# A change to a kernel

A Trainium2 kernel in raw Bass. Each change is traced through the code before it is run; then its result is given, and at the end why.

## The inputs

From the reference program:

~~~python
kernel_name = 'mk_prb_d1_jaxref_r8_d39e0a'
_drawn_inputs = setup_inputs
def setup_inputs(seed: int=0):
    np.random.seed(seed)
    _w = jnp.asarray
    def _L0_attn_setup():
        import jax, jax.numpy as jnp
        import numpy as np
        NUM_BUCKETS = 63
        def _rp_bucket(N):
            rel = jnp.arange(N)[None, :] - jnp.arange(N)[:, None]
            half = NUM_BUCKETS // 2
            return (jnp.clip(rel, -half, half) + half).astype(jnp.int32)
        key = jax.random.key(seed)
        ks = jax.random.split(key, 7)
        B, N, C, H = (4, 128, 128, 16)
        hd = C // H
        g = lambda k, shp, sc: jax.random.normal(k, shp, jnp.float32) * sc
        return {'x': g(ks[0], (B, N, C), 1.0), 'w_qkv': g(ks[1], (3 * C, C), C ** (-0.5)), 'w_proj': g(ks[2], (C, C), C ** (-0.5)), 'b_proj': jnp.zeros((C,), jnp.float32), 'rpe_q_table': g(ks[3], (H, hd, NUM_BUCKETS), 0.02), 'rpe_k_table': g(ks[4], (H, hd, NUM_BUCKETS), 0.02), 'rpe_v_table': g(ks[5], (H, NUM_BUCKETS, hd), 0.02)}
    _L0_attn_in = _L0_attn_setup()
    def _L0_ffn_setup():
        import jax, jax.numpy as jnp
        import numpy as np
        E = 64
        K = 6
        CAP = 64
        ROUTE_SCALE = 1.0
        key = jax.random.key(seed)
        ks = jax.random.split(key, 9)
        B, S, D, I = (2, 128, 128, 88)
        SI = 2 * I
        s = 0.02
        return {'x': jax.random.normal(ks[0], (B, S, D), jnp.float32), 'gate_w': jax.random.normal(ks[1], (E, D), jnp.float32) * s, 'gate_b': jnp.zeros((E,), jnp.float32), 'w1': jax.random.normal(ks[2], (E, I, D), jnp.float32) * s, 'w2': jax.random.normal(ks[3], (E, D, I), jnp.float32) * s, 'w3': jax.random.normal(ks[4], (E, I, D), jnp.float32) * s, 'ws1': jax.random.normal(ks[5], (SI, D), jnp.float32) * s, 'ws2': jax.random.normal(ks[6], (D, SI), jnp.float32) * s, 'ws3': jax.random.normal(ks[7], (SI, D), jnp.float32) * s}
    _L0_ffn_in = _L0_ffn_setup()
    _d = {'L0_attn_x': _L0_attn_in['x'], 'L0_attn_w_qkv': _L0_attn_in['w_qkv'], 'L0_attn_w_proj': _L0_attn_in['w_proj'], 'L0_attn_b_proj': _L0_attn_in['b_proj'], 'L0_attn_rpe_q_table': _L0_attn_in['rpe_q_table'], 'L0_attn_rpe_k_table': _L0_attn_in['rpe_k_table'], 'L0_attn_rpe_v_table': _L0_attn_in['rpe_v_table'], 'L0_ffn_gate_w': _L0_ffn_in['gate_w'], 'L0_ffn_gate_b': _L0_ffn_in['gate_b'], 'L0_ffn_w1': _L0_ffn_in['w1'], 'L0_ffn_w2': _L0_ffn_in['w2'], 'L0_ffn_w3': _L0_ffn_in['w3'], 'L0_ffn_ws1': _L0_ffn_in['ws1'], 'L0_ffn_ws2': _L0_ffn_in['ws2'], 'L0_ffn_ws3': _L0_ffn_in['ws3']}
    _x0 = _d['L0_attn_x']
    _d['L0_attn_x'] = jax.random.normal(jax.random.fold_in(jax.random.key(seed), 1), (4, 1024, 128), dtype=_x0.dtype)
    del _x0
    return _d
def setup_inputs(seed=0):
    import zlib
    import numpy as np
    out = dict(_drawn_inputs(seed))
    spreads = {'L0_attn_b_proj': (0.0, 0.367), 'L0_ffn_gate_b': (0.0, 0.8)}
    factors = {'L0_attn_rpe_q_table': 39.96,
     'L0_attn_rpe_k_table': 64.0,
     'L0_attn_rpe_v_table': 16.493,
     'L0_ffn_gate_w': 8.0,
     'L0_ffn_w1': 8.0,
     'L0_ffn_w2': 8.0,
     'L0_ffn_w3': 8.0,
     'L0_ffn_ws1': 8.0,
     'L0_ffn_ws2': 8.0,
     'L0_ffn_ws3': 8.0}
    for name, (base, spread) in spreads.items():
        noise = np.random.default_rng([zlib.crc32(name.encode()), seed]).standard_normal(out[name].shape)
        drawn = base * np.exp(spread * noise) if base else spread * noise
        out[name] = jnp.asarray(drawn.astype(out[name].dtype))
    for name, factor in factors.items():
        out[name] = (out[name] * factor).astype(out[name].dtype)
    return out
~~~

## The kernel

This version passes the check below. Parts that the changes do not touch are left out, as marked.

~~~python
import concourse.bass as bass
from concourse import mybir
from contextlib import ExitStack
class Sig:
    def __init__(self, sem):
        self.sem = sem
        self.n = 0
class Line:
    def __init__(self):
        self.q = []
        self.seen = {}
    def do(self, f, sig=None, by=1):
# ... lines 13 to 16 left out
        self.q.append(lambda e: f(e).then_inc(sig.sem, by))
        return sig, sig.n
    def dma(self, sig, out, in_):
        return self.do(lambda e: e.dma_start(out, in_), sig, 16)
    def wait(self, sig, n=None):
        n = sig.n if n is None else n
        if n and n > self.seen.get(id(sig), 0):
            self.seen[id(sig)] = n
            self.q.append(lambda e: e.wait_ge(sig.sem, n))
    def after(self, *tokens):
        for t in tokens:
            if t is not None:
                self.wait(*t)
# ... lines 30 to 34 left out
        self.arena, self.at, self.end = arena, start, start + cols
    def carve(self, cols, dt=mybir.dt.float32):
        n = (cols + 1) // 2 if dt is mybir.dt.bfloat16 else cols
        n = (n + 7) // 8 * 8
        v = self.arena[:, self.at:self.at + n]
        self.at += n
        assert self.at <= self.end, (self.at, self.end)
        return (v if dt is mybir.dt.float32 else v.bitcast(dt))[:, 0:cols]
# ... lines 43 to 47 left out
def fused_block(nc, x, w_qkvT, w_qk, w_projT, b_proj, rk, rq, rv, rvL, rvR, gate_wT, gate_b,
# ... lines 49 to 55 left out
    T, NB, H, B = 4096, 32, 16, 4
# ... lines 57 to 61 left out
    EPS = 1e-5
    NEG = -3.0e38
# ... lines 64 to 72 left out
    Vd = scratch("Vd", [H, 128, NB * 8], fp32)
# ... lines 74 to 79 left out
    TX = T + 64
    XNd = scratch("XNd", [TX, 128], fp32)
    Wd = scratch("Wd", [TX * 64, 1], fp32)
# ... lines 83 to 85 left out
    with ctx:
        def sig(name):
            return Sig(ctx.enter_context(nc.semaphore(name)))
        arena = ctx.enter_context(nc.sbuf_tensor("arena", [128, 51 * 1024], fp32))
        psum = ctx.enter_context(nc.psum_tensor("psum", [128, 4096], fp32))
        bank = lambda i: psum[:, 512 * i:512 * i + 512]
        psB, psA = psum[:, 0:1024], [bank(2), bank(3), bank(4)]
        PE, ACTL, DVE, POOL, SP = Line(), Line(), Line(), Line(), Line()
# ... lines 94 to 97 left out
        pool = lambda f: POOL.do(f, oPOOL)
        ev = {}
        whole = Area(arena, 0, 51 * 1024)
        carve = whole.carve
        ident = carve(128)
        wproj = carve(128)
        Sidx = carve(NB * 8, i32).rearrange("p (n k) -> p n k", k=8)
        tokid = carve(NB, i32)
        identb = carve(128, bf16)
        tvl = carve(256).rearrange("p (a n) -> p a n", a=2)
        mx = [carve(48).rearrange("p (n c) -> p n c", c=6) for _ in range(2)]
# ... lines 109 to 112 left out
        dump = [carve(192) for _ in range(2)]
        PVs = [carve(256) for _ in range(2)]
        Vs = carve(NB * 8)
        TK = [carve(3 * 128, bf16).rearrange("p (a n) -> p a n", a=3) for _ in range(2)]
# ... lines 117 to 120 left out
        KLR = [aKLR.carve(2048, bf16).rearrange("p (a n) -> p a n", a=2) for _ in range(3)]
        QS = [aKLR.carve(T, bf16), None]
        K0 = [aKLR.carve(T + 64, bf16), None]
        NSL = 24
# ... lines 125 to 131 stand in the diff
        WB = [aWB.carve(32 * 192).rearrange("p (n c) -> p n c", c=192), None]
        aR1 = whole.area(2048 + 2080)
        QS[1] = aR1.carve(T, bf16)
        K0[1] = aR1.carve(T + 64, bf16)
        aR2 = whole.area(32 * 192)
# ... lines 137 to 143 stand in the diff
        XB = aR3.carve(256)
        W13 = [aR3.carve(704) for _ in range(2)]
        W2 = [aR3.carve(512).rearrange("p (e n) -> p e n", e=4) for _ in range(2)]
        EX = aR3.carve(256)
        HG = aR3.carve(256)
        GG = aR3.carve(256)
        YO = [aR3.carve(512).rearrange("p (e n) -> p e n", e=4) for _ in range(2)]
        Tg = aR3.carve(32, i32)
        Ts = aR3.carve(64, i32)
        Wi = aR3.carve(64, i32)
        ie = aR3.carve(64, i32)
        Wt = aR3.carve(64)
        def again(a, cols):
            start = a.end - cols
            return Area(arena, start, cols)
# ... lines 159 to 165 stand in the diff
        gb = r2.carve(64)
        bp = r2.carve(128)
        n3 = aR3.end - (aR2.end)
        r3 = again(aR3, n3)
        XN = r3.carve(T).rearrange("p (n c) -> p n c", c=128)
        stats = r3.carve(NB * 6).rearrange("p (n c) -> p n c", c=6)
        mv = r3.carve(NB * 2).rearrange("p (n c) -> p n c", c=2)
        rstd = r3.carve(NB)
        eps = r3.carve(1)
        wqkv = r3.carve(384)
        wnat = r3.carve(256).rearrange("p (a n) -> p a n", a=2)
        WF = r3.carve(1024).rearrange("p (a g n) -> p a g n", a=2, g=4)
# ... lines 178 to 180 left out
        tr = r3.carve(2 * 63).rearrange("p (a n) -> p a n", a=2)
        tp = r3.carve(6 * 63, bf16).rearrange("p (a n) -> p a n", a=6)
        tpad = r3.carve(6 * 127, bf16).rearrange("p (a n) -> p a n", a=6)
        VS = again(aDS, T).carve(T).rearrange("p (h n d) -> p h n d", h=H, d=8)
        PC = [Area(arena, aWB.end - 6144 + 3072 * i, 3072).carve(12 * 512, bf16)
              .rearrange("p (t a n) -> p t a n", t=4, a=3) for i in range(2)]
        Rs = again(aP, 3072).carve(4 * 512).rearrange("p (a n) -> p a n", a=4)
        rvs = Area(arena, aP.end - 1024, 1024).carve(63 * 8)
        r0 = again(aWB, 6144)
        T0s = r0.carve(255 * 8)
# ... lines 191 to 197 stand in the diff
        Cp = q3.carve(2048, bf16).rearrange("p (n c) -> p n c", c=64)
        Z = SB.rearrange("p n c -> p (n c)")[:, 0:2048].rearrange("p (n c) -> p n c", c=64)
        KP = RB.rearrange("p n c -> p (n c)")[:, 0:2048].rearrange("p (n c) -> p n c", c=64)
        M8 = q3.carve(256).rearrange("p (n c) -> p n c", c=8)
        Z8 = q3.carve(256).rearrange("p (n c) -> p n c", c=8)
        bad = q3.carve(256).rearrange("p (n c) -> p n c", c=8)
        gm = q3.carve(NB)
        gs = q3.carve(NB)
        e1 = q3.carve(64, i32)
        e1f = q3.carve(64)
        trib = q3.carve(128, bf16)
        oneb = q3.carve(128, bf16)
        trif = q3.carve(128)
        zrow = q3.carve(128)
        sinit = q3.carve(128, i32)
        dX = [sig(f"dma_x{i}") for i in range(8)]
        dIn = [sig(f"dma_in{i}") for i in range(3)]
# ... lines 215 to 252 stand in the diff
            for i in range(4):
                n = 4 * c + i
                t = pe(lambda e, n=n, i=i: e.matmul(bank(5)[:, 128 * i:128 * i + 128], XT[:, 128 * n:128 * n + 128],
                                                    wqkv[:, 256:384], start=True, stop=True, skip_group_check=True))
            ev["pv", c] = t
        def values_out(c):
# ... lines 259 to 278 stand in the diff
            SP.dma(dC, QS[b][72:108, :].rearrange("p (r n) -> p r n", r=4), four(cst[0], 72, 108))
            for lo, hi in ((48, 72), (96, 111)):
                SP.dma(dC, K0[b][lo:hi, 32:32 + T].rearrange("p (r n) -> p r n", r=4), four(cst[1], lo, hi))
            ev["const", b] = SP.dma(dC, TK[b][48:96, :, 0:127],
                                    cst[4, 48:96, 384:768].rearrange("p (a n) -> p a n", a=3)[:, :, 0:127])
        def operand_edges(b):
            POOL.after(ev.get("xtused") if b else None)
            pool(lambda e: e.memset(K0[b][:, 0:32], 0.0))
            ev["edge", b] = pool(lambda e: e.memset(K0[b][:, 32 + T:64 + T], 0.0))
        spare = [(bank(5 + i), sig(f"spare{i}_taken")) for i in range(3)]
        order = [0, 1, 2]
        def next_spare(keep=False):
            i = order.pop(0)
# ... lines 292 to 294 left out
            PE.wait(free)
            return (i, o, free) if keep else (o, free)
        def spares_taken():
            return [(g, g.n) for _, g in spare]
# ... lines 299 to 311 left out
        def rows_of(d, h, first, reps, step, c):
            return bass.AP(tensor=d.tensor, offset=(8 * h * 3 + first) * T + c.start,
                           ap=[[step * T, reps], [3 * T, 8], [1, c.stop - c.start]])
        def load_head(h, b0, b1):
            b = h % 2
            SP.after(ev.get(("B", 32 * (h - 2) + 8 * b1 - 1)), ev.get(("A", 32 * (h - 2) + 8 * b1 - 1)))
            c = slice(1024 * b0, 1024 * b1)
            k = slice(32 + c.start, 32 + c.stop)
# ... lines 320 to 326 stand in the diff
            for r, first, reps in ((0, 0, 3), (3, 0, 2), (5, 0, 1)):
                SP.dma(dK0[b], K0[b][8 * r:8 * r + 8 * reps, k], rows_of(KPd, h, first, reps, 1, c))
            ev["head", h] = SP.dma(dK0[b], K0[b][72:96, k], KFd[8 * h:8 * h + 8, :, c].rearrange("r a n -> (r a) n"))
            ev["headQ", h] = dQS[b], dQS[b].n
        def load_values(h):
            b = h % 2
            SP.after(ev.get(("VB", h - 1)))
            t = SP.dma(dVs, Vs, Vd[h])
            DVE.after(t, ev.get(("PV", 32 * (h - 1) - 1)), ev["ones", b])
            for a in range(2):
                ev["VB", h] = dve(lambda e, a=a: e.tensor_tensor(
                    VB[b][:, a, :, 0:8], Vs.rearrange("p (n d) -> p n d", d=8),
                    tvl[:, a, 8 * h:8 * h + 8].unsqueeze(1).to_broadcast([128, NB, 8]), ALU.add))
        def load_tables(h):
            b = h % 2
            SP.after(ev.get(("OTAB", h - 2)))
            for t, lo, n, w in ((T0d, 0, 128, 255), (TLd, 128, 32, 159), (TRd, 160, 32, 159)):
                src = bass.AP(tensor=t.tensor, offset=h * w * 8, ap=[[8, 128], [1, 8 * n]])
                ev["TT", h] = SP.dma(dTT[b], TT[b][:, lo:lo + n, :].rearrange("p u d -> p (u d)"), src)
        def load_klr(u):
            h, b = divmod(u, 4)
            s, k0 = u % 3, K0[h % 2]
            SP.after(ev.get(("B", 8 * (u - 2) - 1)), ev.get(("A", 8 * (u - 2) - 1)), ev["head", h])
            c = slice(32 + 1024 * b, 32 + 1024 * b + 1024)
            SP.dma(dKLR[s], KLR[s][0:48, :, :], k0[0:48, c].unsqueeze(1).to_broadcast([48, 2, 1024]))
            for a in range(2):
                ev["KLR", u] = SP.dma(dKLR[s], KLR[s][96:108, a, :], k0[72 + 12 * a:84 + 12 * a, c])
        def load_dw(u):
            h, b = divmod(u, 4)
            s = u % 3
            SP.after(ev.get(("B", 8 * (u - 2) - 1)), ev.get(("Af", 16 * (u - 2) - 1)), ev["DWo", h], ev["zero", s])
            for g in range(4):
                v = DWb[32 * g:32 * g + 32, 8 * s * 288:(8 * s + 8) * 288].rearrange("p (n c) -> p n c", c=288)
                src = DWd[h].rearrange("(b n g) (s c) -> b g s n c", b=4, n=8, s=32)[b, g]
                ev["DW", u] = SP.dma(dDW[s], v[:, :, 96 + 32 * g:192 + 32 * g], src)
        def dw_expand(h):
            DVE.after((dTQ, dTQ.n), ev.get(("DWq", h - 1)))
            p = TQ[0:48, 0:96].ap
            src = bass.AP(tensor=TQ.tensor, offset=TQ.offset, ap=[list(p[0])[:1] + [48], [1, 32], [1, 96]])
            ev["TQx", h] = dve(lambda e: e.tensor_copy(TQx[0:48, :, :], src))
        def dw_q(h, s0, ns):
            b = h % 2
            PE.after(ev["head", h], ev["headQ", h], ev["TQx", h], ev["const", b])
# ... lines 370 to 378 left out
        def dw_k(h, k):
            b = h % 2
            PE.wait(dTK[b])
# ... lines 382 to 400 left out
        def otab(h, c):
# ... lines 402 to 407 left out
            for kk in range(2):
                k = 2 * c + kk
                for part in range(2):
                    if part == 1 and not (k < 2 or k > 5):
                        continue
                    for tau in range(4):
# ... lines 414 to 430 left out
                        st = first[tau]
# ... lines 432 to 573 left out
        def dispatch():
# ... lines 575 to 581 left out
            POOL.wait(dSc)
# ... lines 583 to 585 left out
            POOL.wait(dTb)
# ... lines 587 to 631 left out
                def f(c=c):
                    DVE.after(x3)
                    t = dve(lambda e: e.reciprocal(EX[0:88, 64 * c:64 * c + 64], EX[0:88, 64 * c:64 * c + 64]))
                    if c == 3:
                        DVE.after(t, gg, ev.get(("E3", q - 1)))
                        ev["HG", q] = dve(lambda e: e.tensor_tensor(HG[0:88, :], GG[0:88, :], EX[0:88, :], ALU.mult))
                dve_later.append(f)
        def moe3(q):
# ... lines 640 to 649 left out
            for i in range(4):
                POOL.wait(dYa)
                ev["Y", q] = POOL.do(lambda e, i=i: e.indirect_dma_start(
                    out=Yd, out_offset=ix(ap=Ts[0:64, 4 * q + i:4 * q + i + 1], axis=0), in_=YO[q % 2][0:64, i, :],
                    in_offset=None, bounds_check=TX - 1, oob_is_err=True, compute_op=ALU.add), dYa, 16)
        def shared(c, a):
            xs = slice(512 * c, 512 * c + 512)
            PE.after(ev["xt", c], (dIn[2], dIn[2].n))
            o, free = next_spare()
            t = pe(lambda e: e.matmul(o[0:88, :], ws13[:, 88 * a:88 * a + 88], XT[:, xs], start=True, stop=True))
            ACTL.after(t, ev.get(("z", c - 2)))
            s = ACTL.do(lambda e: e.activation(HT[c % 2][0:88, a, :], o[0:88, :], ACT.Silu), free)
            o2, free2 = next_spare()
            t = pe(lambda e: e.matmul(o2[0:88, :], ws13[:, 176 + 88 * a:264 + 88 * a], XT[:, xs], start=True, stop=True))
            ev["xtused"] = t
            DVE.after(s, t)
            ev["ht", c, a] = DVE.do(lambda e: e.tensor_tensor(HT[c % 2][0:88, a, :], o2[0:88, :], HT[c % 2][0:88, a, :], ALU.mult), free2)
        def shared_out(c):
            PE.after(ev["ht", c, 0], ev["ht", c, 1])
            o, free = next_spare()
            for i in range(4):
                for a in range(2):
                    t = pe(lambda e, i=i, a=a: e.matmul(o[:, 128 * i:128 * i + 128], HT[c % 2][0:88, a, 128 * i:128 * i + 128],
# ... lines 673 to 675 left out
            ev["y", c] = DVE.do(lambda e: e.tensor_tensor(
                X[:, 4 * c:4 * c + 4, :], o.rearrange("p (n c) -> p n c", c=128), X[:, 4 * c:4 * c + 4, :], ALU.add), free)
        def gate(i):
            PE.after(ev["xt", 2 * i + 1], (dIn[2], dIn[2].n))
            o, free = next_spare()
            for k in range(8):
# ... lines 682 to 728 stand in the diff
            r = slice(8 * g, 8 * g + 8)
            pe(lambda e: e.matmul(o, trib, Mk[:, r, :].rearrange("p n c -> p (n c)"), start=True, stop=False))
            t = pe(lambda e: e.matmul(o, oneb, Cp[:, r, :].rearrange("p n c -> p (n c)"), start=False, stop=True))
            b3 = o.rearrange("p (n c) -> p n c", c=64)
            DVE.after(t, ev["chain"])
# ... lines 734 to 743 stand in the diff
                    chain(lambda e: e.tensor_scalar(bad[:, :, :], Z8[:, :, :], 0.0, 1.0e6, op0=ALU.is_equal, op1=ALU.mult))
                    chain(lambda e: e.scalar_tensor_tensor(out=Sidx[:, :, :], in0=Z8[:, :, :], scalar=-1.0, in1=bad[:, :, :],
                                                           op0=ALU.add, op1=ALU.add))
                    ev["routed"] = ev["chain"]
            dve_later.append(later)
        xv = x.rearrange("(n p) c -> p n c", p=128)
        SP.dma(dX[0], X[:, 0:4, :], xv[:, 0:4, :])
        for k, o, i in ((0, mk, cmask), (0, tab[:, 0, :], rk), (0, tab[:, 1, :], rq),
                        (0, wnat[:, :, :], w_qk.rearrange("(a p) c -> p a c", p=128)), (0, wqkv, w_qkvT)):
            SP.dma(dIn[k], o, i)
        for i in range(1, 8):
            SP.dma(dX[i], X[:, 4 * i:4 * i + 4, :], xv[:, 4 * i:4 * i + 4, :])
        for k, o, i in ((1, rvs[0:16, :], rv),
                        (2, wg, gate_wT), (2, gb, gate_b.to_broadcast([128, 64])),
                        (2, bp, b_proj.to_broadcast([128, 128])),
                        (2, ws13[:, 0:176], ws1T), (2, ws13[:, 176:352], ws3T),
                        (2, ws2[0:88, 0, :], ws2T[0:88, :]), (2, ws2[0:88, 1, :], ws2T[88:176, :]),
                        (2, tvl[:, 0, :], rvL.to_broadcast([128, 128])), (2, tvl[:, 1, :], rvR.to_broadcast([128, 128])),
                        (2, wproj, w_projT)):
            SP.dma(dIn[k], o, i)
        SP.dma(dC, TQx[48:72, :, :], cst[4, 48:72, 0:96].unsqueeze(1).to_broadcast([24, 32, 96]))
# ... lines 765 to 768 left out
        POOL.after(pool(lambda e: e.memset(ident, 0.0)))
        tIdent = pool(lambda e: e.affine_select(out=ident, in_=ident, pattern=[[-1, 128]],
                                                compare_op=ALU.not_equal, fill=1.0, base=0, channel_multiplier=1))
        for i in range(4):
# ... lines 773 to 779 stand in the diff
        ev["identb"] = dve(lambda e: e.tensor_copy(identb, ident))
        tEps = dve(lambda e: e.memset(eps, EPS))
        POOL.wait(dIn[0])
        tq = pool(lambda e: e.tensor_scalar(tab[:, 1, :], tab[:, 1, :], SCALE, 0.0, op0=ALU.mult, op1=ALU.add))
        ev["tab"] = tq
        POOL.after(tq)
        POOL.after(pool(lambda e: e.tensor_copy(tp[:, 0:2, :], tab[:, :, :])))
        POOL.after(pool(lambda e: e.tensor_tensor(tr[:, :, :], tab[:, :, :], tp[:, 0:2, :], ALU.subtract)))
        POOL.after(pool(lambda e: e.tensor_copy(tp[:, 2:4, :], tr[:, :, :])))
        POOL.after(pool(lambda e: e.tensor_tensor(tp[:, 4:6, :], tr[:, :, :], tp[:, 2:4, :], ALU.subtract)))
# ... lines 790 to 797 stand in the diff
        mkv = mk.rearrange("p (g h s q) -> p g h s q", g=4, h=16, s=2)
        for a in range(2):
            fv = FAB[:, a].rearrange("p g (h s q) -> p g h s q", h=16, s=2)
            for s in range(2):
                col = (0, 62)[s] if a == 0 else (62, 0)[s]
                for g in range(4):
# ... lines 804 to 851 stand in the diff
        pool(lambda e: e.iota(sinit[0:32, :], pattern=[[0, 2], [1, 64]], base=T, channel_multiplier=0))
        t = pool(lambda e: e.memset(zrow, 0.0))
        SP.after(t)
        SP.dma(dInit, SLd.rearrange("(a p) o -> a (p o)", p=128), sinit[0:32, :])
        SP.dma(dInit, XNd[T:TX, :], zrow[0:64, :])
        SP.dma(dInit, Wd[T * 64:TX * 64, :].rearrange("(p n) o -> p (n o)", n=64), zrow[0:64, 0:64])
        ev["init"] = SP.dma(dInit, Yd[T:TX, :], zrow[0:64, :])
        t = pool(lambda e: e.iota(e1, pattern=[[64, 64]], base=1, channel_multiplier=0))
        POOL.after(t)
        pool(lambda e: e.tensor_copy(e1f, e1))
        pool(lambda e: e.memset(oneb, 1.0))
        POOL.after(pool(lambda e: e.memset(trif, 1.0)))
# ... lines 864 to 899 stand in the diff
        POOL.after(t)
        rv3 = rvs[0:16, :].rearrange("p (n d) -> p n d", d=8)
        t0, tl, trr = (v[0:16, :].rearrange("p (n d) -> p n d", d=8) for v in (T0s, TLs, TRs))
        for o, i, z, n in ((t0[:, 96:159, :], rv3, 0, 63), (t0[:, 159:255, :], rv3[:, 62:63, :].to_broadcast([16, 96, 8]), 0, 96),
                           (tl[:, 128:159, :], rv3[:, 0:31, :], 0, 31), (trr[:, 0:31, :], rv3[:, 32:63, :], 62, 31)):
            t = pool(lambda e, o=o, i=i, z=z, n=n: e.tensor_tensor(o, i, rv3[:, z:z + 1, :].to_broadcast([16, n, 8]), ALU.subtract))
        SP.after(t)
        for o, i in ((T0d, T0s), (TLd, TLs), (TRd, TRs)):
            ev["bands"] = SP.dma(dTab, o, i[0:16, :])
# ... lines 909 to 911 left out
        for n in range(-LAG, NT_ + 2):
            na = n + LAG
            b_on, a_on = 0 <= n < NT_, na < NT_
            h, st = divmod(n, 32)
            if n == 0:
                ACTL.after(ev["bands"])
            for half in range(2):
# ... lines 919 to 922 left out
                if dve_later and half == 0:
                    dve_later.pop(0)()
            if na % 8 == 4 and na // 8 + 1 < NU:
                load_klr(na // 8 + 1)
                load_dw(na // 8 + 1)
# ... lines 928 to 934 stand in the diff
                    load_head(h + 2, 0, 3)
                if st == 0 and h + 1 < H:
                    load_head(h + 1, 3, 4)
            if 0 <= n - 1 < NT_:
                pv(n - 1)
            if na % 8 == 1 and 1 <= na // 8 <= NU:
                m_rows(na // 8 - 1)
            if n < 0:
# ... lines 943 to 955 stand in the diff
                    dw_expand(h + 1)
                if st == 3:
                    pend = dw_tasks(h + 1)
                if pend:
# ... lines 960 to 969 stand in the diff
                moe.pop(0)()
        load_tables(H - 1)
        for c in range(4):
            otab(H - 1, c)
        for f in moe:
            f()
            while dve_later:
                dve_later.pop(0)()
        carve = Area(arena, keep_at, 51 * 1024 - keep_at).carve
        ON = carve(T).rearrange("p (b g n) -> p b g n", b=4, g=4)
        RSm = carve(T).rearrange("p (b g n) -> p b g n", b=4, g=4)
        O2 = carve(T).rearrange("p (z n) -> p z n", z=16)
        XO = carve(T).rearrange("p (b n g s) -> p b n g s", b=4, n=8, g=4)
        YR = carve(T).rearrange("p (n c) -> p n c", c=128)
        OU = carve(T).rearrange("p (n c) -> p n c", c=128)
# ... lines 985 to 988 left out
        PE.after(*spares_taken(), ev["P", NT_ - 1], ev["Af", 2 * NT_ - 1])
        for b in range(4):
            for g in range(4):
                SP.dma(dFin[0], ON[:, b, g, :], PVd[:, b, 32 * g:32 * g + 8, :])
                SP.dma(dFin[0], RSm[:, b, g, :], PVd[:, b, 32 * g + 8:32 * g + 9, :].to_broadcast([16, 8, 256]))
        for z in range(16):
            tau, p = divmod(z, 4)
            r0 = 32 * tau + 8 * (3 - p)
            SP.dma(dFin[1], O2[:, z, :], OTd[:, r0:r0 + 8, 256 * p:256 * p + 256])
        SP.dma(dFin[2], YR[:, :, :], Yd[0:T, :].rearrange("(n p) c -> p n c", p=128))
        sFi, sPr, dOut = sig("final_dve"), sig("pe_out"), sig("dma_out")
        DVE.wait(dFin[0])
        DVE.wait(dFin[1])
        for b in range(4):
# ... lines 1003 to 1007 left out
            DVE.wait(sFi)
# ... lines 1009 to 1014 left out
        PE.wait(dIn[2])
        for k in range(8):
            if k % 2 == 0:
                PE.wait(sFi, ev["XO", k // 2])
# ... lines 1019 to 1022 left out
            DVE.wait(sPr, k + 1)
            DVE.wait(dFin[2])
            DVE.do(lambda e, k=k: e.tensor_tensor(OU[:, 4 * k:4 * k + 4, :], bank(k).rearrange("p (n c) -> p n c", c=128),
                                                  YR[:, 4 * k:4 * k + 4, :], ALU.add), sFi)
            SP.wait(sFi)
            SP.dma(dOut, out.rearrange("(n p) c -> p n c", p=128)[:, 4 * k:4 * k + 4, :], OU[:, 4 * k:4 * k + 4, :])
        SP.wait(dOut)
        block = ctx.enter_context(nc.Block())
        @block.sync
        def _(e):
            SP.emit(e)
        @block.scalar
        def _(e):
            ACTL.emit(e)
        @block.vector
        def _(e):
            DVE.emit(e)
        @block.gpsimd
        def _(e):
            POOL.emit(e)
        @block.tensor
        def _(e):
            PE.emit(e)
def _constants():
# ... lines 1047 to 1068 left out
    mask = ((p // 8) == ((q // 8) % 16)) & ((q % 4) == (q // 128))
    return c, mask.astype(np.float32)
def arrays_of(inputs, np, bf16):
    def f(name):
        return np.asarray(inputs["L0_" + name])
    def t(a):
        return np.ascontiguousarray(np.swapaxes(a, -1, -2))
    c, mask = _constants()
# ... lines 1077 to 1110 left out
~~~

## The check

Each version is built for the chip and then run in the instruction-level simulator with its race detector on. The run must end, and the outputs must be finite and agree with the reference within bounds. A version can fail by a data race, a semaphore race, a deadlock, NaN or inf, wrong values, a read of memory that it has not written, or a refusal by the build. The simulator fills memory that was never written with NaN and refuses most reads of bytes that still belong to an earlier tile. The race detector takes semaphore waits and drains, with what follows from them, as order. Queue order serves between TensorE's matmuls and transposes, except in the row-tile case below; on another engine it does not order a compute instruction's write after an earlier compute instruction's read, whatever the distance. It also counts as data races, when nothing orders them, two engines on one PSUM bank and 32-partition quadrant, reads included; two matmuls from different row tiles of one tiling mode into one bank and quadrant; and two Pool instructions in which different Q7 cores both read or both write the same 16 partitions, the cores being counted from each operand's start partition. A wait on an engine's compute instruction covers its earlier compute instructions. Most reads of SBUF or PSUM bytes last written under another tensor's name are refused, padding included.

## Change 1, to the kernel above

~~~diff
--- before.py
+++ after.py
@@ -125,7 +125,7 @@
         aDS = whole.area(3072 + NSL * 288 + 96)
         DS = aDS.carve(3072)
         DWb = aDS.carve(NSL * 288 + 96)
-        VB = [carve(2 * NB * 9).rearrange("p (a n c) -> p a n c", a=2, c=9), None]
+        VB = [carve(2 * NB * 9).rearrange("p (a n c) -> p a n c", a=2, c=9) for _ in range(2)]
         aP = whole.area(3072)
         P = [aP.carve(1024) for _ in range(3)]
         aWB = whole.area(32 * 192)
@@ -137,7 +137,6 @@
         WB[1] = aR2.carve(32 * 192).rearrange("p (n c) -> p n c", c=192)
         aR3 = whole.area(51 * 1024 - whole.at)
         TT = [aR3.carve(192 * 8).rearrange("p (u d) -> p u d", d=8) for _ in range(2)]
-        VB[1] = aR3.carve(2 * NB * 9).rearrange("p (a n c) -> p a n c", a=2, c=9)
         OTs = aR3.carve(1024)
         NG = 16
         XG = [aR3.carve(256).rearrange("p (a c) -> p a c", a=2) for _ in range(2)]
@@ -159,7 +158,7 @@
         XT = again(aR1, 4128).carve(T)
         r2 = again(aR2, 6144)
         X = r2.carve(T).rearrange("p (n c) -> p n c", c=128)
-        HT = [a.carve(1024).rearrange("p (a n) -> p a n", a=2) for a in (r2, again(aP, 3072))]
+        HT = [a.carve(1024).rearrange("p (a n) -> p a n", a=2) for a in (r2, again(aWB, 6144))]
         ws13 = r2.carve(352)
         ws2 = r2.carve(256).rearrange("p (a n) -> p a n", a=2)
         wg = r2.carve(64)
@@ -191,7 +190,8 @@
         TLs = r0.carve(159 * 8)
         TRs = r0.carve(159 * 8)
         q3 = again(aR3, n3)
-        LG = q3.carve(2048).rearrange("p (n c) -> p n c", c=64)
+        LG = again(aP, 3072).carve(2048).rearrange("p (n c) -> p n c", c=64)
+        SC = q3.carve(2048).rearrange("p (n c) -> p n c", c=64)
         SB = q3.carve(NB * 66).rearrange("p (n c) -> p n c", c=66)
         RB = q3.carve(NB * 66).rearrange("p (n c) -> p n c", c=66)
         Mk = q3.carve(2048, bf16).rearrange("p (n c) -> p n c", c=64)
@@ -215,38 +215,47 @@
         dPc = [sig(f"dma_pieces{i}") for i in range(2)]
         dVo, dXN, dTab = sig("dma_v_out"), sig("dma_xn_out"), sig("dma_tables_out")
         dC, dW, dInit, dY0 = sig("dma_constant_rows"), sig("dma_w_out"), sig("dma_init"), sig("dma_y_init")
-        def stats_of(c):
-            DVE.wait(dX[c])
-            for n in range(4 * c, 4 * c + 4):
+        def stats_of(*tiles):
+            DVE.wait(dX[tiles[0] // 4])
+            for n in tiles:
                 t = dve(lambda e, n=n: e.bn_stats(out=stats[:, n, :], in_=X[:, n, :]))
             DVE.after(t)
-            for n in range(4 * c, 4 * c + 4):
-                t = dve(lambda e, n=n: e.bn_aggr(out=mv[:, n, :], in_=stats[:, n, :]))
-            ACTL.after(t, tEps)
+            for n in tiles:
+                ev["mv"] = dve(lambda e, n=n: e.bn_aggr(out=mv[:, n, :], in_=stats[:, n, :]))
+        def deviation(c):
+            ACTL.after(ev["mv"], tEps)
             ev["sd", c] = act(lambda e: e.activation(rstd[:, 4 * c:4 * c + 4], mv[:, 4 * c:4 * c + 4, 1], ACT.Sqrt, bias=eps))
-        def norm(c):
-            DVE.after(ev["sd", c])
-            DVE.after(dve(lambda e: e.reciprocal(rstd[:, 4 * c:4 * c + 4], rstd[:, 4 * c:4 * c + 4])))
-            for n in range(4 * c, 4 * c + 4):
+        def norm(*tiles):
+            c = tiles[0] // 4
+            if tiles[0] % 4 == 0:
+                DVE.after(ev["sd", c])
+                ev["rs", c] = dve(lambda e: e.reciprocal(rstd[:, 4 * c:4 * c + 4], rstd[:, 4 * c:4 * c + 4]))
+            DVE.after(ev["rs", c])
+            for n in tiles:
                 ev["xn", c] = dve(lambda e, n=n: e.tensor_scalar(XN[:, n, :], X[:, n, :], mv[:, n, 0:1], rstd[:, n:n + 1],
                                                                  op0=ALU.subtract, op1=ALU.mult))
         def transposes(c):
             PE.after(tIdent, tPs, ev["xn", c], ev.get(("xt", c - 1)))
             for i in range(4):
                 t = pe(lambda e, i=i: e.transpose(bank(0)[:, 128 * i:128 * i + 128], XN[:, 4 * c + i, :], ident))
-            ACTL.after(t)
+            ev["tr", c] = t
+        def transposed(c):
+            ACTL.after(ev["tr", c])
             ev["xt", c] = act(lambda e: e.activation(XT[:, 512 * c:512 * c + 512], bank(0), ACT.Copy))
-        def product(c, t):
-            PE.after(ev["xt", c], ev.get(("r", c - 1, t)))
+        bank_of = lambda k: bank((1, 2, 3, 4, 6, 7)[k % 6])
+        def product(k):
+            c, t = divmod(k, 4)
+            PE.after(ev["xt", c], ev.get(("r", k - 6)))
+            o = bank_of(k)
             if t < 2:
-                ev["pr", c, t] = pe(lambda e: e.matmul(bank(1 + t), wqkv[:, 128 * t:128 * t + 128],
-                                                       XT[:, 512 * c:512 * c + 512], start=True, stop=True))
+                ev["pr", k] = pe(lambda e: e.matmul(o, wqkv[:, 128 * t:128 * t + 128], XT[:, 512 * c:512 * c + 512],
+                                                    start=True, stop=True))
                 return
             PE.after(ev["wf", t - 2])
             by = lambda v: v.rearrange("p (k g s) -> p g k s", g=4, s=32)
             for g in range(4):
-                ev["pr", c, t] = pe(lambda e, g=g: e.matmul(
-                    by(bank(1 + t))[:, g], WF[:, t - 2, g, :], by(XT[:, 512 * c:512 * c + 512])[:, g],
+                ev["pr", k] = pe(lambda e, g=g: e.matmul(
+                    by(o)[:, g], WF[:, t - 2, g, :], by(XT[:, 512 * c:512 * c + 512])[:, g],
                     start=True, stop=True, skip_group_check=True))
         def values(c):
             PE.after(ev.get(("v", c - 1)))
@@ -259,20 +268,21 @@
             ACTL.after(ev["pv", c])
             ev["v", c] = act(lambda e: e.activation(VS[:, :, 4 * c:4 * c + 4, :].rearrange("p h n d -> p n h d"),
                                                     bank(5).rearrange("p (n h d) -> p n h d", n=4, h=16), ACT.Copy))
-        def first_piece(c, t):
-            ACTL.after(ev["pr", c, t])
+        def first_piece(k):
+            c, t = divmod(k, 4)
+            ACTL.after(ev["pr", k])
             if c >= 2:
                 ACTL.wait(dPc[c % 2], 64 * (c // 2))
-            p = act(lambda e: e.activation(PC[c % 2][:, t, 0, :], bank(1 + t), ACT.Copy))
-            DVE.after(p, ev.get(("p3", c - 1, t)))
-            ev["r", c, t] = dve(lambda e: e.tensor_tensor(Rs[:, t, :], bank(1 + t), PC[c % 2][:, t, 0, :], ALU.subtract))
-        def other_pieces(c, t):
-            ACTL.after(ev["r", c, t])
+            p = act(lambda e: e.activation(PC[c % 2][:, t, 0, :], bank_of(k), ACT.Copy))
+            DVE.after(p, ev.get(("p3", k - 4)))
+            ev["r", k] = dve(lambda e: e.tensor_tensor(Rs[:, t, :], bank_of(k), PC[c % 2][:, t, 0, :], ALU.subtract))
+        def other_pieces(k):
+            c, t = divmod(k, 4)
+            ACTL.after(ev["r", k])
             p = act(lambda e: e.activation(PC[c % 2][:, t, 1, :], Rs[:, t, :], ACT.Copy))
             POOL.after(p)
-            p = pool(lambda e: e.tensor_tensor(PC[c % 2][:, t, 2, :], Rs[:, t, :], PC[c % 2][:, t, 1, :], ALU.subtract))
-            ev["p3", c, t] = p
-            SP.after(p)
+            ev["p3", k] = pool(lambda e: e.tensor_tensor(PC[c % 2][:, t, 2, :], Rs[:, t, :], PC[c % 2][:, t, 1, :], ALU.subtract))
+            SP.after(ev["p3", k])
             SP.dma(dPc[c % 2], (QPd, KPd, QFd, KFd)[t][:, :, 512 * c:512 * c + 512], PC[c % 2][:, t])
         def constant_rows(b):
             four = lambda v, lo, hi: v[lo:hi, :].unsqueeze(1).to_broadcast([hi - lo, 4, 1024])
@@ -320,7 +330,7 @@
             for r, first, reps in ((0, 0, 3), (3, 1, 2), (5, 2, 1)):
                 SP.dma(dQS[b], QS[b][8 * r:8 * r + 8 * reps, c], rows_of(QPd, h, first, reps, 0, c))
             SP.dma(dQS[b], QS[b][48:72, c], QFd[8 * h:8 * h + 8, :, c].rearrange("r a n -> (r a) n"))
-            if b1 == 4:
+            if b0 == 0:
                 SP.after(ev.get(("TQx", h - 1)))
                 SP.dma(dTQ, TQ[0:48, 0:127], TQd[h])
                 SP.dma(dTK[b], TK[b][0:48, :, 0:127], TKd[h].unsqueeze(1).to_broadcast([48, 3, 127]))
@@ -682,47 +692,59 @@
                 n = 8 * i + k
                 t = pe(lambda e, n=n, k=k: e.matmul(o[:, 64 * k:64 * k + 64], XT[:, 128 * n:128 * n + 128], wg,
                                                     start=True, stop=True, skip_group_check=True))
-            ACTL.after(t, ev["xnout"])
+            ACTL.after(t)
             ev["lg", i] = ACTL.do(lambda e: e.activation(LG[:, 8 * i:8 * i + 8, :].rearrange("p n c -> p (n c)"), o, ACT.Copy), free)
         def bc(v, n):
             return v.unsqueeze(2).to_broadcast([128, NB, n])
         def chain(f):
             DVE.after(ev.get("chain"))
             ev["chain"] = dve(f)
-        def choose_a():
+        def exponentials():
             DVE.after(*(ev["lg", i] for i in range(4)))
             chain(lambda e: e.tensor_reduce(out=gm, in_=LG[:, :, :], axis=AX.X, op=ALU.max))
             chain(lambda e: e.tensor_tensor(LG[:, :, :], LG[:, :, :], bc(gm, 64), ALU.subtract))
             LGf = LG.rearrange("p n c -> p (n c)")
             ACTL.after(ev["chain"])
             ev["exp"] = act(lambda e: e.activation(LGf, LGf, ACT.Exp))
-        def choose_b():
+        def softmax():
             DVE.after(ev["exp"])
             chain(lambda e: e.tensor_reduce(out=gs, in_=LG[:, :, :], axis=AX.X, op=ALU.add))
             chain(lambda e: e.reciprocal(gs, gs))
-            chain(lambda e: e.tensor_tensor(LG[:, :, :], LG[:, :, :], bc(gs, 64), ALU.mult))
-            chain(lambda e: e.memset(SB[:, :, 64:66], -1.0e30))
-            chain(lambda e: e.tensor_tensor(SB[:, :, 0:64], LG[:, :, :], gb.unsqueeze(1).to_broadcast([128, NB, 64]), ALU.add))
-        def choose_c():
+            POOL.after(ev["chain"], ev["xnout"])
+            for g in range(4):
+                r = slice(8 * g, 8 * g + 8)
+                t = pool(lambda e, r=r: e.tensor_tensor(SC[:, r, :], LG[:, r, :], gs[:, r].unsqueeze(2).to_broadcast([128, 8, 64]),
+                                                        ALU.mult))
+            pool(lambda e: e.memset(SB[:, :, 64:66], -1.0e30))
+            POOL.after(t)
+            for g in range(4):
+                r = slice(8 * g, 8 * g + 8)
+                ev["sb", g] = pool(lambda e, r=r: e.tensor_tensor(SB[:, r, 0:64], SC[:, r, :],
+                                                                  gb.unsqueeze(1).to_broadcast([128, 8, 64]), ALU.add))
+        def best(g):
+            DVE.after(ev["sb", g], ev["chain"])
+            for n in range(8 * g, 8 * g + 8):
+                t = dve(lambda e, n=n: e.max(out=M8[:, n, :], in_=SB[:, n, 0:64]))
+            DVE.after(t)
+            ev["chain"] = dve(lambda e: e.memset(M8[:, 8 * g:8 * g + 8, 6:8], -1.0e30))
+        def chosen(g):
+            r = slice(8 * g, 8 * g + 8)
             DVE.after(ev["chain"])
-            for n in range(NB):
-                ev["chain"] = dve(lambda e, n=n: e.max(out=M8[:, n, :], in_=SB[:, n, 0:64]))
-            chain(lambda e: e.memset(M8[:, :, 6:8], -1.0e30))
-            DVE.after(ev["chain"])
-            for n in range(NB):
-                ev["chain"] = dve(lambda e, n=n: e.match_replace(out=RB[:, n, :], in_to_replace=M8[:, n, :],
-                                                                 in_values=SB[:, n, :], imm_value=NEG))
-            chain(lambda e: e.tensor_tensor(Mk[:, :, :], SB[:, :, 0:64], RB[:, :, 0:64], ALU.not_equal))
-            ev["mask"] = ev["chain"]
-            chain(lambda e: e.tensor_tensor(LG[:, :, :], LG[:, :, :], Mk[:, :, :], ALU.mult))
-            SP.after(ev["chain"])
-            ev["wout"] = SP.dma(dW, Wd[0:T * 64, :].rearrange("(n p e) o -> p n (e o)", p=128, e=64), LG[:, :, :])
-            POOL.after(ev["mask"])
-            t = pool(lambda e: e.memset(Cp[:, 0, :], 0.0))
-            for n in range(1, NB):
-                POOL.after(t)
-                t = pool(lambda e, n=n: e.tensor_tensor(Cp[:, n, :], Cp[:, n - 1, :], Mk[:, n - 1, :], ALU.add))
-            ev["cp"] = t
+            for n in range(8 * g, 8 * g + 8):
+                t = dve(lambda e, n=n: e.match_replace(out=RB[:, n, :], in_to_replace=M8[:, n, :],
+                                                       in_values=SB[:, n, :], imm_value=NEG))
+            DVE.after(t)
+            ev["chain"] = dve(lambda e: e.tensor_tensor(Mk[:, r, :], SB[:, r, 0:64], RB[:, r, 0:64], ALU.not_equal))
+            POOL.after(ev["chain"])
+            t = pool(lambda e: e.tensor_tensor(SC[:, r, :], SC[:, r, :], Mk[:, r, :], ALU.mult))
+            if g == 3:
+                SP.after(t)
+                ev["wout"] = SP.dma(dW, Wd[0:T * 64, :].rearrange("(n p e) o -> p n (e o)", p=128, e=64), SC[:, :, :])
+                t = pool(lambda e: e.memset(Cp[:, 0, :], 0.0))
+                for n in range(1, NB):
+                    POOL.after(t)
+                    t = pool(lambda e, n=n: e.tensor_tensor(Cp[:, n, :], Cp[:, n - 1, :], Mk[:, n - 1, :], ALU.add))
+                ev["cp"] = t
         def place(g):
             PE.after(ev["cp"], ev["tri"])
             o, free = next_spare()
@@ -734,10 +756,10 @@
             a = dve(lambda e: e.scalar_tensor_tensor(out=KP[:, r, :], in0=b3, scalar=64.0, in1=Mk[:, r, :],
                                                      op0=ALU.is_lt, op1=ALU.mult))
             b = DVE.do(lambda e: e.tensor_tensor(Z[:, r, :], b3, e1f.unsqueeze(1).to_broadcast([128, 8, 64]), ALU.add), free)
+            POOL.after(a, b)
+            z = pool(lambda e: e.tensor_tensor(Z[:, r, :], Z[:, r, :], KP[:, r, :], ALU.mult))
             def later():
-                DVE.after(a, b)
-                t = dve(lambda e: e.tensor_tensor(Z[:, r, :], Z[:, r, :], KP[:, r, :], ALU.mult))
-                DVE.after(t)
+                DVE.after(z)
                 for n in range(8 * g, 8 * g + 8):
                     ev["chain"] = dve(lambda e, n=n: e.max(out=Z8[:, n, :], in_=Z[:, n, :]))
                 if g == 3:
@@ -773,7 +795,7 @@
             tPs = dve(lambda e, i=i: e.memset(psum[:, 1024 * i:1024 * i + 1024], 0.0))
         for b in range(2):
             ev["mx"] = pool(lambda e, b=b: e.memset(mx[b].rearrange("p n c -> p (n c)"), NEG))
-        ev["ones", 0] = pool(lambda e: e.memset(VB[0][:, :, :, 8:9], 1.0))
+            ev["ones", b] = pool(lambda e, b=b: e.memset(VB[b][:, :, :, 8:9], 1.0))
         operand_edges(0)
         ev["zero", 0] = pool(lambda e: e.memset(DWb[:, 0:2304], 0.0))
         DVE.after(tIdent)
@@ -790,8 +812,9 @@
         pool(lambda e: e.tensor_copy(tpad[:, :, 32:95], tp[:, :, :]))
         pool(lambda e: e.tensor_copy(tpad[:, :, 0:32], tp[:, :, 0:1].to_broadcast([128, 6, 32])))
         tPad = pool(lambda e: e.tensor_copy(tpad[:, :, 95:127], tp[:, :, 62:63].to_broadcast([128, 6, 32])))
-        stats_of(0)
-        norm(0)
+        stats_of(0, 1, 2, 3)
+        deviation(0)
+        norm(0, 1, 2, 3)
         DVE.wait(dIn[0])
         DVE.after(ev["tab"])
         t = dve(lambda e: e.tensor_scalar(wqkv[:, 0:128], wqkv[:, 0:128], SCALE, None, op0=ALU.mult))
@@ -804,48 +827,58 @@
                     ev["fab"] = dve(lambda e, a=a, s=s, g=g, fv=fv, col=col: e.tensor_scalar(
                         fv[:, g, :, s, :], mkv[:, g, :, s, :], tab[:, a, col:col + 1], (SCALE, 1.0)[a],
                         op0=ALU.mult, op1=ALU.mult))
-        stats_of(1)
+        stats_of(4, 5, 6, 7)
+        deviation(1)
         transposes(0)
+        transposed(0)
         PE.after(ev["fab"])
         for a in range(2):
             t = pe(lambda e, a=a: e.matmul(bank(6 + a), wnat[:, a, :], FAB[:, a].rearrange("p g n -> p (g n)"),
                                            start=True, stop=True))
             ACTL.after(t)
             ev["wf", a] = act(lambda e, a=a: e.activation(WF[:, a].rearrange("p g n -> p (g n)"), bank(6 + a), ACT.Copy))
-        for c in range(8):
-            product(c, 0)
-            product(c, 1)
-            first_piece(c, 0)
-            if c + 1 < 8:
-                norm(c + 1)
-            first_piece(c, 1)
-            product(c, 2)
-            other_pieces(c, 0)
-            first_piece(c, 2)
-            product(c, 3)
-            other_pieces(c, 1)
-            first_piece(c, 3)
-            if c + 1 < 8:
+        product(0)
+        product(1)
+        norm(4, 5, 6, 7)
+        for k in range(33):
+            c, t = divmod(k, 4)
+            if k < 32:
+                first_piece(k)
+            if t == 1 and c < 7:
                 transposes(c + 1)
-            values(c)
-            other_pieces(c, 2)
-            values_out(c)
-            if c + 2 < 8:
-                stats_of(c + 2)
-            other_pieces(c, 3)
-            if c == 0:
+            if k + 2 < 32:
+                if t == 2:
+                    transposed(c + 1)
+                product(k + 2)
+            if t == 3:
+                values(c)
+            if c < 6:
+                n = 4 * c + 8
+                if t < 2:
+                    stats_of(n + 2 * t, n + 2 * t + 1)
+                if t == 1:
+                    deviation(c + 2)
+                if t > 1:
+                    norm(n + 2 * t - 4, n + 2 * t - 3)
+            if t == 0 and c:
+                values_out(c - 1)
+            if k:
+                other_pieces(k - 1)
+            if k == 2:
                 SP.after(tPad)
                 REP_Q = (0, 0, 0, 1, 1, 2)
                 REP_K = (0, 1, 2, 0, 1, 0)
                 for r in range(6):
                     SP.dma(dTab, TQd[:, 8 * r:8 * r + 8, :], tpad[:, 2 * REP_K[r], :])
                     SP.dma(dTab, TKd[:, 8 * r:8 * r + 8, :], tpad[:, 2 * REP_Q[r] + 1, :])
-        for g in range(4):
-            SP.after((dPc[g % 2], dPc[g % 2].n))
-        load_head(0, 0, 4)
-        load_klr(0)
-        SP.after(ev["v", 7])
-        ev["vout"] = SP.dma(dVo, Vd.rearrange("h p n -> p h n"), VS.rearrange("p h n d -> p h (n d)"))
+            if k == 28:
+                SP.after((dTab, dTab.n), (dPc[0], 64 * 3), (dPc[1], 64 * 3))
+                load_head(0, 0, 3)
+                for u in range(3):
+                    load_klr(u)
+                dw_expand(0)
+        SP.after((dPc[0], dPc[0].n), (dPc[1], dPc[1].n))
+        load_head(0, 3, 4)
         ev["xnout"] = SP.dma(dXN, XNd[0:T, :].rearrange("(n p) c -> p n c", p=128), XN[:, :, :])
         POOL.after(ev["pv", 7], ev["xnout"])
         ev["slots"] = pool(lambda e: e.iota(tokid, pattern=[[128, NB]], base=0, channel_multiplier=1))
@@ -864,36 +897,40 @@
         POOL.after(pool(lambda e: e.affine_select(out=trif, in_=trif, pattern=[[1, 128]], compare_op=ALU.is_gt,
                                                   fill=0.0, base=0, channel_multiplier=-1)))
         ev["tri"] = pool(lambda e: e.tensor_copy(trib, trif))
-        POOL.after(ev["vout"])
-        ev["zero", 1] = ev["zero", 2] = pool(lambda e: e.memset(DWb[:, 2304:NSL * 288 + 96], 0.0))
         POOL.after((dIn[2], dIn[2].n), ev["xn", 7])
         for i in range(4):
             ev["bp", i] = pool(lambda e, i=i: e.tensor_tensor(X[:, 8 * i:8 * i + 8, :], X[:, 8 * i:8 * i + 8, :],
                                                               bp.unsqueeze(1).to_broadcast([128, 8, 128]), ALU.add))
-        PE.after(ev["v", 7], ev["wf", 1], *(ev["r", 7, t] for t in range(4)))
+        PE.after(ev["v", 7], ev["wf", 1], ev["r", 31])
         for i in range(4):
             gate(i)
-        choose_a()
+        exponentials()
         todo = []
         for c in range(8):
             todo += [lambda c=c: shared(c, 0), lambda c=c: shared(c, 1)]
             if c:
                 todo.append(lambda c=c: shared_out(c - 1))
         todo.append(lambda: shared_out(7))
-        for f in todo[:3]:
+        for f in todo[:2]:
             f()
-        dw_expand(0)
-        choose_b()
         for f in dw_tasks(0):
             f()
+        softmax()
         load_dw(0)
+        SP.after(ev["v", 7])
+        ev["vout"] = SP.dma(dVo, Vd.rearrange("h p n -> p h n"), VS.rearrange("p h n d -> p h (n d)"))
+        POOL.after(ev["vout"])
+        ev["zero", 1] = ev["zero", 2] = pool(lambda e: e.memset(DWb[:, 2304:NSL * 288 + 96], 0.0))
         load_values(0)
-        for f in todo[3:6]:
+        route = [lambda g=g: best(g) for g in range(4)] + [lambda g=g: chosen(g) for g in range(4)]
+        place_ = [lambda g=g: place(g) for g in range(4)]
+        for f in todo[2:6]:
             f()
-        choose_c()
-        for f in todo[6:10]:
+        for f in route[:3]:
             f()
-        del todo[0:10]
+        for f in todo[6:8]:
+            f()
+        del todo[0:8], route[0:3]
         POOL.after((dPc[0], dPc[0].n), (dPc[1], dPc[1].n), (dIn[1], dIn[1].n))
         for v in (T0s, TLs, TRs):
             t = pool(lambda e, v=v: e.memset(v[0:16, :], 0.0))
@@ -928,7 +965,8 @@
             if n == 0:
                 operand_edges(1)
                 SP.after(ev["xtused"], ev["edge", 1])
-                load_head(1, 0, 4)
+                load_head(1, 0, 3)
+                load_head(1, 3, 4)
                 constant_rows(1)
             if n >= 24 and st in (24, 0):
                 if st == 24 and h + 2 < H:
@@ -943,13 +981,13 @@
                 for f in todo[:2]:
                     f()
                 del todo[:2]
-                if n >= -4:
-                    place(n + 4)
+            if route:
+                route.pop(0)()
+            elif place_ and n >= -2:
+                place_.pop(0)()
             if n == 1:
                 ev["residual"] = SP.dma(dY0, Yd[0:T, :].rearrange("(n p) c -> p n c", p=128), X[:, :, :])
             if n == 12:
-                POOL.after(ev["routed"])
-                ev["ones", 1] = pool(lambda e: e.memset(VB[1][:, :, :, 8:9], 1.0))
                 dispatch()
             if n >= 0 and h + 1 < H:
                 if st == 2:
@@ -960,10 +998,10 @@
                     pend.pop(0)()
                     if st in (6, 8) and pend:
                         pend.pop(0)()
-                if st == 14:
-                    load_tables(h)
                 if st == 18:
                     load_values(h + 1)
+            if st == 13 and h >= 1:
+                load_tables(h - 1)
             if n >= 0 and st in (15, 18, 21, 24) and h >= 1:
                 otab(h - 1, (st - 15) // 3)
             if n >= MOE_FROM and st in MOE_AT and moe:
~~~

### Trace

1. Hunks in order.
 - `VB` becomes two carves from `whole`; `VB[1]` leaves `aR3`.
 - `HT[1]` moves from `aP` to `again(aWB, 6144)`.
 - `LG` moves from `q3` to `again(aP, 3072)`; `SC` takes its old place.
 - `stats_of` and `norm` are split by tile, `transposes` loses its ACT copy to `transposed`, and `product` is renumbered by `k`; product `k` uses `bank_of(k)`, six banks.
 - `first_piece` and `other_pieces` are renumbered by `k`.
 - `load_head` fetches TQ/TK when `b0 == 0`.
 - `gate` drops its wait on `ev["xnout"]`; the choice becomes `exponentials`, `softmax`, `best`, `chosen`, with multiplies on Pool; `place` moves a multiply to Pool.
 - `ev["ones", b]` is set for both `b` early.
 - The preparation loop is re-pipelined; `load_head(0, 0, 3)`, three `load_klr` and `dw_expand(0)` now stand at `k == 28`.
 - `vout` and the zeroing of DWb move later.
 - In the main loop, `route` and `place_` are popped per step, and `load_tables` moves.

2. Space. `VB` is 576 columns each. One more comes from `whole` before `aR3`, and one leaves `aR3`, whose size is the remainder. `q3` and `r3` have size `n3`, the whole of `aR3`, now 576 columns shorter. `SC` is 2048 columns, exactly what `LG` was. Part of the `r3` list is unseen, so its total cannot be formed; nothing printed shows an overflow.

3. Banks. `bank((1,2,3,4,6,7)[k % 6])`: k=0 gives 1, k=4 gives 6, k=6 gives 1 again. `product(k)` waits on `ev["r", k-6]`. `r` is the DVE read of the bank, and it follows the ACT read `p`, so both readers are done. Banks 6 and 7 were read earlier by the `WF` activations: product 4 is issued at k=2, after product 2, which waits `ev["wf", 0]`; product 3 waits `ev["wf", 1]` ahead of product 5 in bank 7. Banks 0 and 5 keep their own waits through `ev["xt", c-1]` and `ev["v", c-1]`. Closed.

4. Can the SP wait at `k == 28`, `(dPc[0], 64 * 3)`, be met by chunk 6's DMAs? Chunks 0, 2 and 4 give 3*4*16 = 192. Chunk 6's pieces (k = 24..27) start with ACT's `ACTL.wait(dPc[c % 2], 64 * (c // 2))`, also 192, so chunk 6's increments come only after 192 has been reached. For dPc[1] the DMA of k=28 is issued by SP after this wait. `load_head(0, 0, 3)` reads columns 0..3071, that is chunks 0..5. Closed by the ACT wait. `load_klr(0..2)` needs only those columns and waits on that `head`.

5. `Rs` and `LG`. `Rs = again(aP, 3072).carve(4 * 512)` starts at the first column of `aP`. `LG = again(aP, 3072).carve(2048)` starts at the same column. `Rs[:, t, :]` is columns 512t..512t+511; `LG[:, 8*i:8*i+8, :]` is columns 512i..512i+511. So gate `i` overwrites `Rs[:, i, :]` exactly.

6. Who last reads `Rs`? For k = 28..31, `other_pieces` has ACT read `Rs[:, t, :]` and then Pool, in `ev["p3", k] = pool(... Rs[:, t, :], PC[...1, :], ALU.subtract)`. The question is what makes ACT's write of `LG` wait for `p3` 28..31.

7. The waits ahead of that write: `ACTL.after(t)`, with t on PE. PE has `PE.after(ev["v", 7], ev["wf", 1], ev["r", 31])`, then `ev["xt", 2 * i + 1]` and `dIn[2]`. `ev["r", 31]` is DVE; it waited `ev["p3", k - 4]` = `p3` 27. DVE's `dw_expand(0)` waits dTQ, whose DMA was put on SP at k=28, after `other_pieces(27)`: again only `p3` 27. ACT's own dPc[1] wait at chunk 7 reaches 192, chunks 1, 3 and 5, so at most `p3` 23. `dIn[2]` is an input load.

8. Does the spare bank close it? `PE.wait(free)` waits the count of a bank's earlier takings. These gates are the first uses printed for banks 5..7 as spares, and such a count comes from ACT or DVE readers, not from Pool. The body at lines 292-294 is unseen, but its visible callers pass no Pool token.

9. Before the change the writer had `ACTL.after(t, ev["xnout"])`. `xnout` was a DMA issued by SP after `SP.after((dPc[g % 2], ...))`, so it covered every `p3`. That wait is gone from `gate`. It now stands in `softmax` as `POOL.after(ev["chain"], ev["xnout"])`, protecting `SC` and `SB` over `XN` but not `LG` over `Rs`. Pool's read of `Rs[:, 0, :]` at k=28 and ACT's write of `LG[:, 0:8, :]` are therefore unordered: a write after a read on two engines. The same holds for k = 29..31 against gates 1..3.

10. `HT[1]` against `PC[0]`. Both start at `aWB`'s first column. `shared(1, 0)` is `todo[2]`, issued after `dw_tasks(0)`, whose `dw_q` has `PE.after(ev["head", h], ...)`. Head 0's last part, `load_head(0, 3, 4)`, follows SP's full dPc waits. PE's later matmul, and ACT after it, inherit that order. Closed.

11. `HT[1]` against `T0s`. `r0 = again(aWB, 6144)` and `T0s = r0.carve(255 * 8)` take columns 0..2039 of `aWB`; `HT[1]` takes 0..1023, rows 0..87, and `T0s` is written on rows 0..15. Pool's memset of `T0s` waits dPc and dIn[1]. `todo[7]` is `shared_out(1)`, PE reading `HT[1]`; no Pool wait on that PE token or on `ev["y", 1]` is printed before the memset. `shared(3, 0)` later writes `HT[1]` from ACT in the n < 0 steps, while ACT waits `ev["bands"]` only at n == 0. So the `T0s` band data and `HT[1]` also collide, which could damage values as well.

12. Softmax on Pool: `SC` over `XN` waits `xnout`; `sb` follows `t`; `best` waits `ev["sb", g]`. The operands are in SBUF, which Pool may use; `Z` and `KP` are SBUF too, while DVE reads the PSUM bank. `max` and `match_replace` are unchanged. Closed.

13. `load_values(1)` needs `ev["ones", 1]`, now written early under its own bytes. No circular wait appears among the printed SP, Pool and DVE waits: `softmax` waits `xnout`, queued on SP before it. Closed.

14. Ranking. The earliest fault is steps 5-9, a missing order between Pool's last reads of `Rs` and ACT's first write of `LG`; it holds on every schedule as a lack of order. Step 11 is a second race, later. The forecast is a data race.

Verdict before the run: it fails with a data race (chance of passing: 4 in 100).

### Result

The version failed with a data race.

~~~text
RaceCondition: Single-core race (core 0)
WRITE(arena) without proper synchronization with prior op READ(arena) which is Pool instruction #51, but this WRITE is only synchronized with Pool instructions through #50.
Prior Instruction I-11722 :  PL TensorTensor wait:S[act_done]>=84 out=[dt.bfloat16@arena_set+58560:[[104448, 128], [1, 512]]] in=[dt.float32@arena_set+22624:[[52224, 128], [1, 512]], dt.bfloat16@arena_set+58048:[[104448, 128], [1, 512]]] op=AluOpType.subtract  update:S[pool_done]++1
Current Instruction I-1882 : ACT Activation wait:S[pe_done]>=154 out=[dt.float32@arena_set+22624:[[52224, 128], [1, 512]]] in=[dt.float32@psum_set+2560:[[4096, 128], [1, 512]], 0, 1, 0] func=ActivationFunctionType.Copy  update:S[spare0_taken]++1
~~~

## Trying a fix

Steps 5 to 9 found it. The prior READ is `p3` 28, Pool instruction #51, on `Rs[:, 0, :]` at 22624; the WRITE is gate 0's ACT copy there. Its `pe_done` wait of 154 carries Pool only through #50. Each gate must wait for `p3` 28+i. Step 11's `HT[1]` and a dropped `routed` wait need mending too.

~~~diff
--- before.py
+++ after.py
@@ -159,5 +159,5 @@
         r2 = again(aR2, 6144)
         X = r2.carve(T).rearrange("p (n c) -> p n c", c=128)
-        HT = [a.carve(1024).rearrange("p (a n) -> p a n", a=2) for a in (r2, again(aWB, 6144))]
+        HT = [a.carve(1024).rearrange("p (a n) -> p a n", a=2) for a in (r2, again(aWB, 1024))]
         ws13 = r2.carve(352)
         ws2 = r2.carve(256).rearrange("p (a n) -> p a n", a=2)
@@ -693,5 +693,5 @@
                 t = pe(lambda e, n=n, k=k: e.matmul(o[:, 64 * k:64 * k + 64], XT[:, 128 * n:128 * n + 128], wg,
                                                     start=True, stop=True, skip_group_check=True))
-            ACTL.after(t)
+            ACTL.after(t, ev["p3", 28 + i])
             ev["lg", i] = ACTL.do(lambda e: e.activation(LG[:, 8 * i:8 * i + 8, :].rearrange("p n c -> p (n c)"), o, ACT.Copy), free)
         def bc(v, n):
@@ -989,4 +989,5 @@
                 ev["residual"] = SP.dma(dY0, Yd[0:T, :].rearrange("(n p) c -> p n c", p=128), X[:, :, :])
             if n == 12:
+                POOL.after(ev["routed"])
                 dispatch()
             if n >= 0 and h + 1 < H:
~~~

Gate i overwrites exactly `Rs[:, i, :]`, and `p3` 28+i is queued earlier, so the wait closes the race without a cycle. `HT[1]` takes the last 1024 columns of `aWB`; the band tables end at column 4584 of 6144, and head 0's load already orders it after `PC[1]`. The `routed` wait likely repeats one inside `dispatch`. The risks are unseen users of `aWB` and faults elsewhere in the new pipeline that the first race hid; a pass is likelier than not. Chance of passing: 77 in 100.

The patched version failed with a data race.

~~~text
RaceCondition: Single-core race (core 0)
READ(Vd) without proper synchronization with prior op WRITE(Vd) that updates dma_v_out to 16, but this READ only waited on dma_v_out >= 0. Both are SDMA packets (numbered per (queue, engine) ring, over the whole run, in the order their producers registered them): prior is packets on HWDGE queue of SP (qSPDynamicHW) engines 0,1,2,3,4,5,6,7,8,9,10,11,12,13,14,15 (#116 on engine 0); current is packets on HWDGE queue of SP (qSPDynamicHW) engines 0,1,2,3,4,5,6,7,8,9,10,11,12,13,14,15 (#117 on engine 0): same ring (engine 0), but no packet from #116 up to (not including) #117 carries DMB, and a bit  [cut]
[cut]
~~~

### A second try, on top of the first

The first fault is gone: the run now stops at another race that it hid. The READ of `Vd` is `t = SP.dma(dVs, Vs, Vd[h])` in `load_values(0)`; the WRITE is `vout`, which raises `dma_v_out` to 16. They are neighbours on the SP ring, #116 and #117 on engine 0, and the read knows that semaphore only at 0. The rest of the message is cut. The change moved `vout` below `load_dw(0)`, directly before `load_values(0)`. Only Pool waits for it there, through `POOL.after(ev["vout"])`, and `SP.after(ev.get(("VB", h - 1)))` waits for nothing at h = 0. A later read on one ring is not ordered after an earlier write, so SP has to wait for the full count. The wait belongs in `load_values`, the only printed reader of `Vd`; later heads find it already seen.

~~~diff
--- before.py
+++ after.py
@@ -341,5 +341,5 @@
         def load_values(h):
             b = h % 2
-            SP.after(ev.get(("VB", h - 1)))
+            SP.after(ev.get(("VB", h - 1)), ev["vout"])
             t = SP.dma(dVs, Vs, Vd[h])
             DVE.after(t, ev.get(("PV", 32 * (h - 1) - 1)), ev["ones", b])
~~~

`ev["vout"]` is set before the first `load_values`, and its DMA waits only for `ev["v", 7]`, so SP's new wait can always end; it orders every read of `Vd` after the write. Other moved reads have their waits: `TQd` and `TKd` on `dTab`, the pieces on `dPc`, and the `K0` copies on `head`. What remains is a fault still hidden in the main loop or in lines left out, chiefly around `aWB` and the areas that `SC` and `Z` share. Chance of passing: 77 in 100.

The patched version passed the check.

The pass confirms both waits and shows no further fault. The patch cures the faults (it was not run on a chip). No run tested the `HT[1]` move or `POOL.after(ev["routed"])` alone; the latter, called needed and then likely repeated, was a guess at `dispatch`'s left-out lines. `load_tables(0)` still names no wait for `ev["bands"]`, so its order rests on other waits.

## Why change 1 failed

The rule for the first fault, from the check, is that a write needs a path of semaphore waits from an earlier read on another engine. Before the change `LG` lay in `q3`, and `ACTL.after(t, ev["xnout"])` stood in front of its write, behind both `dPc` totals and so behind every `p3`.

A chip could be harmed: by the Trainium skill's architecture page engines run in parallel and order only through semaphores, so a late Pool subtract could read logits and send a wrong third piece to `QPd`.

The second fault has its own rule: a DMA's read after an earlier DMA's write is not ordered even within one ring, and nothing is ordered across engines. The Trainium skill's page on DMA asks for a wait on the first DMA's completion semaphore before the second is issued. Before the change `vout` was issued ahead of `gate` and `dw_tasks(0)`, so a path through that work likely reached SP before `load_values(0)`; it rests on left-out lines.

The trace in hindsight. The forecast of a data race was right, and steps 5 to 9 decided it. Step 8 rested partly on the left-out body of `next_spare`; the first message settles that doubt, since the write was ordered with Pool only through #50.

Step 11's second race, `T0s` over `HT[1]`, was never reported, because the first race stopped the check and the first try then moved `HT[1]`. In the patched version it holds columns 5120 to 6143 of `aWB`, while the three band tables sum to 2040 + 1272 + 1272 = 4584, so they no longer overlap.

The trace noted in step 1 that `vout` moves later, but did not ask which SP wait then covers the read of `Vd`. That was the fault the first one hid.

To carry over. When a buffer is moved onto another buffer's columns, or a wait is dropped because its old reason is gone, list the last readers and writers of those columns on every engine and find the order that covers the final one, not the one four trips earlier. When a DMA write or the DMA that reads its bytes is moved, find the wait that proves the write complete, made by the engine that issues the read or reaching it through another engine's waits.
